# A change to a kernel

A Trainium2 kernel in Tile. Each change is traced through the code before it is run; then its result is given, and at the end why.

## The inputs

From the reference program:

~~~python
kernel_name = 'mk_gnn_preln_d1_gnn_r8_ca77dd'
_drawn_inputs = setup_inputs
def setup_inputs(seed: int=0):
    np.random.seed(seed)
    _w = jnp.asarray
    def _rec_inputs():
        import jax
        import jax.numpy as jnp
        _gk = jax.random.key(seed)
        x = -0.000202 + 1 * jax.random.normal(jax.random.fold_in(_gk, 1), (6250, 128), jnp.float32)
        src = jax.random.randint(jax.random.fold_in(_gk, 2), (200000,), 0, 6250, jnp.int32)
        dst = jnp.minimum((6250 * jax.random.uniform(jax.random.fold_in(_gk, 3), (200000,)) ** 2.0).astype(jnp.int32), 49999)
        _o = jnp.argsort(dst, stable=True)
        src = src[_o]
        dst = dst[_o]
        edge_attr_20 = jax.random.uniform(jax.random.fold_in(_gk, 11), (200000, 20), jnp.float32, 0.0, 1)
        edge_weight1 = jax.random.uniform(jax.random.fold_in(_gk, 13), (200000, 1), jnp.float32, 0.0, 1)
        return (x, src, dst, edge_attr_20, edge_weight1)
    x, src, dst, edge_attr_20, edge_weight1 = _rec_inputs()
    def _L0_gnn_setup():
        import jax, jax.numpy as jnp
        import numpy as np
        N_ATOMS = 6250
        N_PAIRS = 200000
        F = 128
        NF = 128
        RBF = 20
        LOG2 = float(np.log(2.0))
        def shifted_softplus(x):
            return jax.nn.softplus(x) - LOG2
        key = jax.random.key(seed)
        ks = jax.random.split(key, 12)
        inv = lambda n: 1.0 / np.sqrt(n)
        return {'atomic_embedding': jax.random.normal(ks[0], (N_ATOMS, F), jnp.float32), 'pair_indices': jax.random.randint(ks[1], (2, N_PAIRS), 0, N_ATOMS, jnp.int32), 'f_ij': jax.random.uniform(ks[2], (N_PAIRS, RBF), jnp.float32), 'f_ij_cutoff': jax.random.uniform(ks[3], (N_PAIRS, 1), jnp.float32), 'W_in': jax.random.normal(ks[4], (F, NF), jnp.float32) * inv(F), 'W_f1': jax.random.normal(ks[5], (RBF, NF), jnp.float32) * inv(RBF), 'b_f1': jnp.zeros((NF,), jnp.float32), 'W_f2': jax.random.normal(ks[6], (NF, NF), jnp.float32) * inv(NF), 'b_f2': jnp.zeros((NF,), jnp.float32), 'W_o1': jax.random.normal(ks[7], (NF, F), jnp.float32) * inv(NF), 'b_o1': jnp.zeros((F,), jnp.float32), 'W_o2': jax.random.normal(ks[8], (F, F), jnp.float32) * inv(F), 'b_o2': jnp.zeros((F,), jnp.float32)}
    _L0_gnn_all = _L0_gnn_setup()
    _L0_gnn_in = {k: v for k, v in _L0_gnn_all.items() if k in ('W_in', 'W_f1', 'b_f1', 'W_f2', 'b_f2', 'W_o1', 'b_o1', 'W_o2', 'b_o2')}
    del _L0_gnn_all
    return {'x': x, 'src': src, 'dst': dst, 'edge_attr_20': edge_attr_20, 'edge_weight1': edge_weight1, 'L0_gnn_W_in': _L0_gnn_in['W_in'], 'L0_gnn_W_f1': _L0_gnn_in['W_f1'], 'L0_gnn_b_f1': _L0_gnn_in['b_f1'], 'L0_gnn_W_f2': _L0_gnn_in['W_f2'], 'L0_gnn_b_f2': _L0_gnn_in['b_f2'], 'L0_gnn_W_o1': _L0_gnn_in['W_o1'], 'L0_gnn_b_o1': _L0_gnn_in['b_o1'], 'L0_gnn_W_o2': _L0_gnn_in['W_o2'], 'L0_gnn_b_o2': _L0_gnn_in['b_o2']}
def setup_inputs(seed=0):
    import zlib
    import numpy as np
    out = dict(_drawn_inputs(seed))
    spreads = {'L0_gnn_b_f1': (0.0, 0.1),
     'L0_gnn_b_f2': (0.0, 0.1),
     'L0_gnn_b_o1': (0.0, 0.1),
     'L0_gnn_b_o2': (0.0, 0.1)}
    factors = {}
    for name, (base, spread) in spreads.items():
        noise = np.random.default_rng([zlib.crc32(name.encode()), seed]).standard_normal(out[name].shape)
        drawn = base * np.exp(spread * noise) if base else spread * noise
        out[name] = jnp.asarray(drawn.astype(out[name].dtype))
    for name, factor in factors.items():
        out[name] = (out[name] * factor).astype(out[name].dtype)
    return out
~~~

## The kernel

This version passes the check below. Parts that the changes do not touch are left out, as marked.

~~~python
from contextlib import ExitStack
import concourse.bass as bass
import concourse.tile as tile
from concourse import mybir
from concourse._compat import with_exitstack
F32 = mybir.dt.float32
BF16 = mybir.dt.bfloat16
I32 = mybir.dt.int32
I16 = mybir.dt.int16
F16 = mybir.dt.float16
AF = mybir.ActivationFunctionType
ALU = mybir.AluOpType
AX = mybir.AxisListType
PSUM = bass.MemoryType.PSUM
DRAM = bass.MemoryType.DRAM
SP = mybir.EngineType.SP
EPS = 1e-5
P = 128
SC = 1024
SEG = 512
GRP = 16
CAP = 32
BCAP = 16
OVC = 128
SLOTS = GRP * BCAP + OVC
MPEARLY = (2, 4, 5, 7, 8, 10, 11, 13, 14)
MP0 = 16
MPGAPS = (2,)
MPEND = 1
RND = 8
RLAST = 2
RKQ = 8
ULAG = 7
UOFF = RND // 2
UFIRST = (18, 18, 16, 22)
AT = {
    "pm": (1, "D2"), "rem1": (2, "DM"), "rem2": (2, "DR"), "ext": (2, "AX"), "p0": (3, "PE2"), "p1": (3, "PE2"),
    "p2": (4, "PE1"), "p3": (4, "PE1"), "o0": (4, "A0"), "o1": (4, "A0"), "o2": (5, "L"), "o3": (5, "A0"), "rg0": (4, "A1"), "rg1": (5, "A1"),
    "over_pe": (1, "PE1"), "over_out": (1, "PE1"), "over_idx": (5, "DM"), "over_dg": (6, "L"), "over_row": (6, "PE2"),
    "over_eq": (1, "D0"), "over_sum": (8, "PE2"), "over_copy": (1, "A0"), "over_ji": (2, "DM"), "over_int": (3, "AX"),
    "so0": (-4, "D2"), "so1": (-2, "D2"), "so2": (-1, "DR"), "evac": (1, "DM"), "unit": (0, "PE2"), "rk_group": (-6, "DR"),
    "rk_local": (-2, "D2"), "rk_count": (-5, "PE2"), "rk_own": (-4, "D0"), "rk_over": (-2, "PE2"), "rk_slot": (-1, "D1"),
    "stat": (-1, "DR"), "rs0": (0, "AX"), "norm": (0, "D2"), "tp": (1, "PE2"), "relu": (2, "AE"), "mm": (2, "PE1"),
    "x1": (3, "L"), "rm": (3, "D0"), "x2": (3, "A2"), "x3": (4, "DR"), "fmax": (-4, "D2"), "f1": (0, "A1"),
    "f2": (0, "D2"), "f3": (1, "A2"), "f4": (1, "D2"), "l_eq": (1, "DM"), "l_count": (2, "PE2"), "l_dup": (1, "D0"),
    "l_scan": (1, "D1"), "l_before": (1, "PE2"), "l_index": (1, "D0"), "l_id": (2, "DR"), "l_place": (4, "PE2"),
    "l_take": (1, "D0"), "l_dg": (0, "AE"), "l_same": (1, "D0"), "l_sum": (1, "PE2"), "l_copy": (1, "L"),
    "l_ji": (1, "DM"), "l_int": (4, "L"),
}
UCLASS = 0
LSHIFT = 0
MAGIC = 12582912.0
BIG = 1024
SW = 16
LEARLY = 12
LLAG = 12
LASTLAG = 5
LCAP = 7
EQ_AT = (4, 0, 12, 8)
LZERO = (9, 11, 13, 41)
PW = 387
MW = 388
PREP_GAP = 9
TAIL_AHEAD = 5
WIN = 21
WSEG = 256
HB = 64
NR = 3 * WIN
NACC = 4
FPARTS = ((0, 3), (3, 2), (5, 1))
CQ = 16
EARLY_N = 256
ZMAX = 60.0
HALF_AT = 64
@with_exitstack
def tile_gnn(ctx: ExitStack, tc: tile.TileContext, x, fB, cT, srcT, srcr, srci, dstr, win_, wf1, wf2, bias, bo1c, wo1,
             wo2, consts, ident, cmap, out, n_edges):
    nc = tc.nc
    N = out.shape[0]
    NP = x.shape[0]
    NB, RB, BE = fB.shape
    EP = NB * BE
    KF = 6 * RB
    K1 = KF + 3
    FE = RB * BE // P
    NSC = EP // SC
    HALF = NSC // 2
    spread = big(NSC)
    NCH = -(-n_edges // P)
    NQ = -(-NCH // 4)
    NPT = NP // P
    groups = node_groups(NP)
    tgroups = [(g * 512, min(4, (NP - g * 512) // P)) for g in range(-(-NP // 512))]
    NG = len(groups)
    caps = base_caps(NP, NSC)
    ACC_R = NP + P
    GN = NP // GRP
    ZR = 10 if ACC_R % 10 == 0 else 1
    ZEARLY = 3
    K1_END, K2_END, K3_END = 0, 16, 100
    Z2, Z3 = range(ZR), range(14, 14 + 3 * ZR, 3)
    mpq = sorted_quads(NQ)
    mpi = {q: n for n, q in enumerate(mpq)}
    ulist = unit_list(mpq)
    units = {u[0] for u in ulist}
    mbufs = [max(len(qs) + sum(q > qs[-1] and q + 4 <= i for q in mpq) for i, s, n, qs in ulist if s // 2 == j)
             for j in range(2)]
    splain = [q for q in range(NQ) if q not in mpi]
    plain = {q: n for n, q in enumerate(splain)}
    NS = len(splain)
    SR = -(-NS // 2)
    LB, LE = listed(NS) if spread else (0, 0)
    CE = min(128, EP // P) if spread else EP // P
    CB = min(4 * NS + 64, EP // P) if spread else 0
    lend = splain[LE - 1] if LE else 0
    scat = [0] * (NQ + 60)
    for q in splain:
        scat[q + (2 if LB <= plain[q] < LE else 4)] += min(4, NCH - 4 * q)
    NW = -(-(LE - LB) // SW)
    LR = P * NW
    ZL = ACC_R // ZR // P
    wsize = [min(SW, LE - LB - SW * w) for w in range(NW)]
    wend = [splain[LB + SW * w + wsize[w] - 1] for w in range(NW)]
    wlag = [LLAG] * (NW - 1) + [LASTLAG]
    for w in range(NW):
        scat[wend[w] + wlag[w] + 4] += 1
    for q in mpq[1::2] + mpq[-1:] * (len(mpq) % 2):
        scat[q + 10] += 1
    RET = max(120, sum(scat) - 64)
    ret_at = min(i for i in range(len(scat)) if sum(scat[:i + 1]) >= RET)
    cp = ctx.enter_context(tc.tile_pool(name="cp", bufs=1))
    dp = ctx.enter_context(tc.tile_pool(name="dp", bufs=1, space=DRAM))
    pg = ctx.enter_context(tc.tile_pool(name="pg", bufs=2))
    edge = ctx.enter_context(ExitStack())
    ld = edge.enter_context(tc.tile_pool(name="ld", bufs=3))
    wk = edge.enter_context(tc.tile_pool(name="wk", bufs=2))
    sp_ = edge.enter_context(tc.tile_pool(name="sp", bufs=4))
    ps = edge.enter_context(tc.tile_pool(name="ps", bufs=2, space=PSUM))
    accs = []
    for k in range(NACC):
        a_ = dp.tile([ACC_R + LR, P], F32, name=f"acc{k}")
        accs.append(a_)
    tab = dp.tile([NP * 3, P], BF16, name="tab")
    reld = dp.tile([NSC, SC], BF16, name="reld")
    src16 = dp.tile([NSC, SC], I16, name="src16")
    fsd = dp.tile([NB, 3, RB * BE], BF16, name="fsd")
    dropd = dp.tile([P, EP // P], BF16, name="dropd")
    con = cp.tile([P, 16], F32, name="con")
    fmax = cp.tile([P, NB], F32, name="fmax")
    zcol = cp.tile([P, 4], F32, name="zcol")
    loads = {}
    st = {}
    fst = {}
    idt = cp.tile([P, P], F32, name="idt")
    win_sb = cp.tile([P, P], F32, name="win_sb")
    w1f = wk.tile([K1, P], F32, tag="a", name="w1f")
    w2 = cp.tile([P, P], F32, name="w2")
    bf = wk.tile([P, P], F32, tag="dg", name="bf", bufs=1)
    bo2b = cp.tile([P, P], F32, name="bo2b")
    bo1_sb = cp.tile([P, 1], F32, name="bo1_sb")
    nbo1 = cp.tile([P, 1], F32, name="nbo1")
    srcT_sb = cp.tile([P, EP // P], I16, name="srcT_sb")
    wo1_sb = cp.tile([P, P], F32, name="wo1_sb")
    wo2_sb = cp.tile([P, P], F32, name="wo2_sb")
    accT = cp.tile([P, NP], F32, name="accT")
    zero = cp.tile([P, ACC_R // ZR], F32, name="zero")
    wgtb = cp.tile([P, 1], BF16, name="wgtb")
    iotw = cp.tile([P, GN // 2 + SLOTS], F16, name="iot")
    iot = iotw[:, GN // 2:]
    tri = cp.tile([P, P], BF16, name="tri")
    unit2 = cp.tile([P, 2, P], BF16, name="unit2")
    trib = cp.tile([P, P], BF16, name="trib")
    iotp = cp.tile([P, SLOTS], F16, name="iotp")
    onesb = cp.tile([P, P], BF16, name="onesb")
    onesf = cp.tile([P, P], F32, name="onesf")
    dropT = cp.tile([P, EP // P], BF16, name="dropT")
    exts = []
    for i in range(2):
        ext_ = cp.tile([P, 4 * RKQ, 4], BF16, name=f"ext{i}")
        exts.append(ext_)
    mos = []
    for i in range(2):
        mo_ = cp.tile([P, PW + 1], BF16, name=f"mo{i}")
        mos.append(mo_)
    rowid = con[:, 0:1]
    wgt = con[:, 1:2]
    wgt2 = con[:, 2:3]
    trash = con[:, 3:4]
    half = con[:, 4:5]
    lane = con[:, 13:14]
    off = con[:, 14:15]
    def zero_piece(eng, k, j, parts=1):
        v = accs[k][:ACC_R].rearrange("(p t) f -> p (t f)", p=P).rearrange("p (r e) -> r p e", r=ZR)
        w = ACC_R // ZR // parts
        for h in range(parts):
            eng.dma_start(v[j][:, h * w:(h + 1) * w], zero[:, :w])
    def zero_list(k):
        for a in range(0, NW, ZL):
            b = min(a + ZL, NW)
            v = accs[k][ACC_R + P * a:ACC_R + P * b].rearrange("(p t) f -> p (t f)", p=P)
            nc.sync.dma_start(v, zero[:, :(b - a) * P])
    def rows(t, o, T):
        n = min(T, 2)
        return t[o:o + T * P, :].rearrange("(h p t) f -> p h (t f)", p=P, t=n)
    def wide(t, T):
        return t.rearrange("p (h t) f -> p h (t f)", t=min(T, 2))
    def nodes(t, o, T):
        return t[:, o:o + T * P].rearrange("f (h p t) -> f h t p", p=P, t=min(T, 2))
    def tiles(t, T):
        return t[:, :T].rearrange("f (h t) p -> f h t p", t=min(T, 2))
    pst = {}
    def xt_load(g):
        o, T = groups[g]
        t_ = ld.tile([P, 2, P], F32, tag="xt", name="xt", bufs=2)
        nc.sync.dma_start(wide(t_[:, :T], T), rows(x, o, T))
        pst["x", g] = t_
    def prep_stat(g):
        o, T = groups[g]
        bn = wk.tile([P, 4, 6], F32, tag="bn", name="bn", bufs=1)
        mv = wk.tile([P, 4, 2], F32, tag="mv", name="mv", bufs=1)
        for t in range(T):
            nc.vector.bn_stats(bn[:, t], pst["x", g][:, t])
        for t in range(T):
            nc.vector.bn_aggr(mv[:, t], bn[:, t])
        var = wk.tile([P, 4], F32, tag="var", name="var", bufs=1)
        nc.vector.tensor_scalar(var[:, :T], mv[:, :T, 1], EPS, None, op0=ALU.add)
        pst[g] = {"mv": mv, "var": var}
    def prep_rs0(g):
        T = groups[g][1]
        r0 = wk.tile([P, 4], F32, tag="r0", name="r0", bufs=1)
        nc.scalar.activation(r0[:, :T], pst[g]["var"][:, :T], AF.Ln)
        nc.scalar.activation(r0[:, :T], r0[:, :T], AF.Exp, scale=-0.5)
        pst[g]["r0"] = r0
    def prep_norm(g):
        o, T = groups[g]
        rs = wk.tile([P, 4], F32, tag="rs", name="rs", bufs=1)
        r0 = pst[g]["r0"]
        nc.vector.tensor_tensor(rs[:, :T], r0[:, :T], r0[:, :T], op=ALU.mult)
        nc.vector.tensor_tensor(rs[:, :T], rs[:, :T], pst[g]["var"][:, :T], op=ALU.mult)
        nc.vector.tensor_scalar(rs[:, :T], rs[:, :T], -0.5, 1.5, op0=ALU.mult, op1=ALU.add)
        nc.vector.tensor_tensor(rs[:, :T], rs[:, :T], r0[:, :T], op=ALU.mult)
        xn = wk.tile([P, 2, P], F32, tag="rm", name="xn", bufs=1)
        for t in range(T):
            nc.vector.tensor_scalar(xn[:, t], pst["x", g][:, t], pst[g]["mv"][:, t, 0:1], rs[:, t:t + 1],
                                    op0=ALU.subtract, op1=ALU.mult)
        pst[g]["xn"] = xn
    def prep_tp(g):
        T = groups[g][1]
        hps = ps.tile([P, 4, P], F32, tag="B", name="hps", bufs=4)
        for t in range(T):
            nc.tensor.transpose(hps[:, t, :], pst[g]["xn"][:, t, :], idt)
        pst[g]["hps"] = hps
    def prep_relu(g):
        T = groups[g][1]
        h = wk.tile([P, 2, P], F32, tag="h", name="h", bufs=1)
        nc.scalar.activation(h[:, :T], pst[g]["hps"][:, :T], AF.Relu)
        pst[g]["h"] = h
    def prep_mm(g):
        T = groups[g][1]
        xps = ps.tile([P, 4, P], F32, tag="B", name="xps", bufs=4)
        for t in range(T):
            nc.tensor.matmul(xps[:, t, :], pst[g]["h"][:, t, :], win_sb, start=True, stop=True)
        pst[g]["xs"] = xps
    def prep_x1(g):
        T = groups[g][1]
        x3 = wk.tile([P, 2, 3, P], BF16, tag="x3", name="x3", bufs=1)
        nc.scalar.copy(x3[:, :T, 0], pst[g]["xs"][:, :T])
# ... lines 268 to 273 left out
    def prep_x2(g):
        T = groups[g][1]
        nc.scalar.copy(pst[g]["x3"][:, :T, 1], pst[g]["rm"][:, :T])
# ... lines 277 to 291 left out
    def fb_1(b):
        f3 = wk.tile([P, 3, FE], BF16, tag="f3", name="f3", bufs=2)
        nc.scalar.copy(f3[:, 0], fst[b]["f"])
# ... lines 295 to 301 left out
    def fb_3(b):
        nc.scalar.copy(fst[b]["f3"][:, 1], fst[b]["fr"])
    def fb_4(b):
# ... lines 305 to 307 left out
        late["fb"] = fst.pop(b)["f"]
# ... lines 309 to 327 left out
        wn = ld.tile([P, 2, P], BF16, tag="wn", name="wn")
# ... lines 329 to 363 left out
    def plainq(q):
        return q not in mpi and not LB <= plain[q] < LE
    def s1_eq(q):
# ... lines 367 to 369 left out
        if n < min(LB, 10):
            o = EQ_AT[n // 3] * GN + n % 3 * SEG
# ... lines 372 to 384 left out
    def l_eq(k):
        n = 2 * k
        eq = wk.tile([P, 4, P, 2], BF16, tag="eql", name="eql", bufs=2)
        nc.vector.tensor_tensor(eq, sbs.pop(k).rearrange("p (b i t) -> p b i t", b=4, t=2),
# ... lines 389 to 391 left out
    def l_count(g):
        t = ps.tile([P, 512], F32, tag="B", name="lcnt", bufs=4)
        for k in range(2):
            eq = lst.pop(("eq", 2 * g + k))
# ... lines 396 to 398 left out
    def l_dup(w, g):
# ... lines 400 to 402 left out
        nc.vector.tensor_scalar(lst["dup", w][:, 16 * g:16 * g + 16], lst.pop(("cnt", gg))[:, :16], wgt2, None,
# ... lines 404 to 414 left out
    def l_before(w):
        t = ps.tile([P, 512], F32, tag="B", name="lpre", bufs=4)
        nc.tensor.matmul(t[:, 0:1], tri, lst.pop(("tot", w)), start=True, stop=True)
        lst["pre", w] = t
    def l_index(w):
        n0 = 4 * (LB + SW * w)
        n = 4 * wsize[w]
        dup, j, pre = lst.pop(("dup", w))[:, :n], lst.pop(("j", w)), lst.pop(("pre", w))[:, 0:1]
# ... lines 423 to 427 left out
        nc.vector.tensor_scalar(bad, row, float(P), None, op0=ALU.is_gt)
# ... lines 429 to 437 left out
    def l_id(w):
        n0 = 4 * (LB + SW * w)
        jd = lst.pop(("jd", w))
# ... lines 441 to 450 left out
    def l_place(w):
        t = ps.tile([P, 512], F32, tag="B", name="lid", bufs=4)
        oh, two = lst.pop(("oh", w)), lst.pop(("two", w))
# ... lines 454 to 457 left out
    def l_take(w):
        nc.vector.tensor_reduce(idl[:, w:w + 1], lst.pop(("lid", w))[:, 0:2], axis=AX.X, op=ALU.add)
# ... lines 460 to 465 left out
    def l_start(j):
        mp["L", j] = {"so": idl[:, j:j + 1]}
# ... lines 468 to 471 left out
    def l_same(j):
        eq = wk.tile([P, P], F32, tag="leq", name="leq", bufs=1)
        nc.vector.tensor_scalar(eq, mp["L", j].pop("row")[:, :P], idl[:, j:j + 1], None, op0=ALU.is_equal)
        mp["L", j]["eq"] = eq
    def l_sum(j):
        t = ps.tile([P, 512], F32, tag="B", name="lsum", bufs=4)
# ... lines 478 to 481 left out
    def l_copy(j):
        s = sp_.tile([P, 132], F32, tag="os", name="os", bufs=6)
        nc.scalar.copy(s[:, :P + 1], mp["L", j].pop("sum")[:, :P + 1])
# ... lines 485 to 494 left out
        wn = loads[q // 2][2]
# ... lines 496 to 515 left out
    def s2_m(q):
        if q in mpi:
# ... lines 518 to 530 left out
            pp = ps.tile([P, 2, 256], F32, tag="B", name="pp", bufs=4)
# ... lines 532 to 535 left out
    def s3_copy(q, h):
# ... lines 537 to 540 left out
        nc.scalar.copy(st[q]["s"][:, 2 * h:2 * h + 2, :129], st[q]["p"][h][:, :, :129])
# ... lines 542 to 580 left out
    mp = {}
    def rank_group(r):
# ... lines 583 to 586 left out
        nc.vector.tensor_scalar(srcf[:, :nc4], srcT_sb[:, o:o + nc4], float(GN // 2), None, op0=ALU.subtract)
        srcf = srcf[:, :nc4]
        cnt = wk.tile([P, 4 * RKQ], F32, tag="cnt", name="cnt", bufs=1)[:, :nc4]
        nc.vector.tensor_scalar(cnt, srcf, 1.0 / GN, 0.5 / GN, op0=ALU.mult, op1=ALU.add)
# ... lines 591 to 596 left out
    def rank_local(r):
        nc4 = rk[r]["n"]
        ext = exts[r % 2]
        nc.vector.scalar_tensor_tensor(ext[:, :nc4, 1], rk[r]["cnt"], float(-GN), rk[r]["srcf"], op0=ALU.mult,
                                       op1=ALU.add)
        nc.scalar.copy(ext[:, :nc4, 2], rk[r]["cnt"])
# ... lines 603 to 618 left out
    def rank_count(r):
        n = rk[r]["n"]
        t = ps.tile([P, 512], F32, tag="B", name="rkp", bufs=4)
        before_me(t[:, :n * GRP], rk[r]["G"].rearrange("p x g -> p (x g)"), GRP, 2, own=True)
        rk[r]["ps"] = t
    def rank_own(r):
        n = rk[r]["n"]
        rank = wk.tile([P, 4 * RKQ], F32, tag="rank", name="rank", bufs=1)[:, :n]
        nc.vector.tensor_reduce(rank, rk[r]["ps"][:, :n * GRP].rearrange("p (x g) -> p x g", g=GRP), axis=AX.X,
                                op=ALU.max)
        ov = wk.tile([P, 4 * RKQ], BF16, tag="ov", name="ov", bufs=1)[:, :n]
        nc.vector.tensor_scalar(ov, rank, float(BIG + BCAP), None, op0=ALU.is_ge)
        rk[r]["rank"], rk[r]["ov"] = rank, ov
    def rank_over(r):
        t = ps.tile([P, 512], F32, tag="B", name="rko", bufs=4)
        before_me(t[:, :rk[r]["n"]], rk[r]["ov"], 1, 8)
        rk[r]["po"] = t
    def rank_slot(r):
        n = rk[r]["n"]
        po = rk[r]["po"][:, :n]
        ov = rk[r]["ov"]
        a = wk.tile([P, 4 * RKQ], F32, tag="ra", name="ra", bufs=1)[:, :n]
        nc.vector.scalar_tensor_tensor(a, rk[r]["cnt"], float(BCAP), rk[r]["rank"], op0=ALU.mult, op1=ALU.add)
        t = wk.tile([P, 4 * RKQ], F32, tag="rt", name="rt", bufs=1)
        tn = t[:, :n]
        nc.vector.scalar_tensor_tensor(tn, po, float(BIG + GRP * BCAP), a, op0=ALU.add, op1=ALU.subtract)
        nc.vector.tensor_tensor(tn, tn, ov, op=ALU.mult)
        nc.vector.tensor_tensor(a, a, tn, op=ALU.add)
        nc.vector.scalar_tensor_tensor(tn, po, float(OVC), ov, op0=ALU.is_ge, op1=ALU.mult)
        pos = wk.tile([P, 4 * RKQ], F32, tag="pos", name="pos")
        nc.vector.scalar_tensor_tensor(pos[:, :n], tn, 4096.0, a, op0=ALU.mult, op1=ALU.add)
        o = 4 * (NS + RKQ * r)
        nc.vector.tensor_copy(dropT[:, o:o + n], tn)
        rk[r] = {"pos": pos, "ext": rk[r]["ext"]}
    def perm_oh(q):
        r, j = divmod(mpi[q], RKQ)
        pm = pg.tile([P, 4, SLOTS], BF16, tag="pm", name="pm")
        for c in range(4):
            nc.vector.tensor_scalar(pm[:, c], iotp, rk[r]["pos"][:, 4 * j + c:4 * j + c + 1], None,
                                    op0=ALU.is_equal)
        mp.setdefault(q, {})["pm"] = pm
    def high(t):
        return t.bitcast(BF16)[:, :, 1::2]
    def part_new(q):
        mp.setdefault(q, {})["pt"] = pg.tile([P, 4, MW], F32, tag="pt", name="pt", bufs=3)
        return mp[q]["pt"]
    def part_rem(q, k):
        pt = mp[q]["pt"]
        a = pt[:, :, (k - 1) * P:k * P]
        nc.vector.tensor_tensor(pt[:, :, k * P:(k + 1) * P], a, high(a), op=ALU.subtract)
        if k == 2:
            del st[q]
    def part_ext(q):
        r, j = divmod(mpi[q], RKQ)
        nc.scalar.copy(mp[q]["pt"][:, :, 3 * P:MW], rk[r]["ext"][:, 4 * j:4 * j + 4])
    def permute(q, k):
        h, s = divmod(k, 2)
        t = ps.tile([P, 512], F32, tag="B", name="pq", bufs=4)
        for c in (2 * h, 2 * h + 1):
            nc.tensor.matmul(t[:, :MW], mp[q]["pm"][:, c, s * P:(s + 1) * P], high(mp[q]["pt"][:, c:c + 1, :MW])[:, 0],
                             start=(c == 2 * h), stop=(c == 2 * h + 1))
        mp[q]["q", k] = t
    def perm_out(q, k):
        h, s = divmod(k, 2)
        if s == 0:
            mp[q]["sg", h] = wk.tile([P, 2, MW], BF16, tag="eq", name="sg", bufs=3)
        nc.scalar.copy(mp[q]["sg", h][:, s], mp[q].pop(("q", k))[:, :MW])
    def regroup(q, h):
        sg = mp[q].pop(("sg", h))
        for j in range(2):
            if h == 0:
                mp[q]["ms", j] = wk.tile([P, 2, MW], BF16, tag=f"ms{j}", name="mst", bufs=mbufs[j])
            nc.sync.dma_start(mp[q]["ms", j][h::2].rearrange("p s f -> p (s f)"),
                              sg[j * HB:(j + 1) * HB].rearrange("p s f -> p (s f)"))
    def over_pe(q):
        qs = mpq[mpi[q] // 2 * 2:mpi[q] + 1]
        t = ps.tile([P, 512], F32, tag="B", name="po", bufs=4)
        for p in qs:
            for c in range(4):
                nc.tensor.matmul(t[:, :PW], mp[p]["pm"][:, c, GRP * BCAP:], high(mp[p]["pt"][:, c:c + 1, :PW])[:, 0],
                                 start=(p == qs[0] and c == 0), stop=(p == q and c == 3))
        mp[q]["po"] = t
    def over_out(q):
        nc.scalar.copy(mos[mpi[q] // 2 % 2][:, :PW], mp[q].pop("po")[:, :PW])
    def over_idx(q):
        mo = mos[mpi[q] // 2 % 2]
        so = sp_.tile([P, 1], F32, tag="ovs", name="ovs", bufs=5)
        nc.vector.scalar_tensor_tensor(so, mo[:, PW - 1:PW], float(GN), mo[:, PW - 2:PW - 1], op0=ALU.mult, op1=ALU.add)
        mp[q]["so"] = so
    def over_dg(q):
        jd = sp_.tile([P, 2], F32, tag="ojd", name="ojd", bufs=5)
        nc.scalar.activation(jd[:, 0:1], mp[q]["so"], AF.Identity, bias=off)
        mp[q]["jd"] = jd
    def over_row(q):
        t = ps.tile([P, 512], F32, tag="B", name="orow", bufs=4)
        if q in mpi:
            mo = mos[mpi[q] // 2 % 2]
            for k in range(2):
                nc.tensor.matmul(t[:, :P], mo[:, PW - 2 + k:PW - 1 + k].to_broadcast([P, P]), unit2[:, k],
                                 start=(k == 0), stop=(k == 1))
        else:
            nc.tensor.matmul(t[:, :P], onesf, mp[q]["dg"], start=True, stop=True)
        mp[q]["row"] = t
    def over_eq(q):
        eq = wk.tile([P, P], BF16, tag="oeq", name="oeq", bufs=1)
        nc.vector.tensor_scalar(eq, mp[q].pop("row")[:, :P], mp[q]["so"], None, op0=ALU.is_equal)
        mp[q]["eq"] = eq
    def over_sum(q):
        t = ps.tile([P, 512], F32, tag="B", name="osum", bufs=4)
        mo = mos[mpi[q] // 2 % 2]
        nc.tensor.matmul(t[:, :P + 4], mp[q]["eq"], mo[:, 2 * P:], start=True, stop=False)
        nc.tensor.matmul(t[:, :P], mp[q]["eq"], mo[:, P:2 * P], start=False, stop=False)
        nc.tensor.matmul(t[:, :P], mp[q]["eq"], mo[:, :P], start=False, stop=True)
        mp[q]["sum"] = t
    def over_copy(q):
        s = sp_.tile([P, 132], F32, tag="os", name="os", bufs=6)
        nc.scalar.copy(s[:, :P + 4], mp[q].pop("sum")[:, :P + 4])
        mp[q]["os"] = s
    def over_ji(q):
        s, jd = mp[q]["os"], mp[q]["jd"]
        nc.vector.scalar_tensor_tensor(jd[:, 1:2], s[:, P + 3:P + 4], wgt2, jd[:, 0:1], op0=ALU.is_lt, op1=ALU.mult)
    def over_int(q):
        ji = sp_.tile([P, 1], I32, tag="oji", name="oji", bufs=5)
        nc.scalar.activation(ji, mp[q]["jd"][:, 1:2], AF.Identity, bias=trash)
        mp[q]["ji"] = ji
    def over_scatter(q):
        scatter(mp[q]["os"][:, :P], mp[q]["ji"][:, 0:1])
    def unit_oh(s, qs, h):
        for q in qs[h * len(qs) // 3:(h + 1) * len(qs) // 3]:
            so = wk.tile([P, GN], BF16, tag="so", name="so", bufs=RND + 2)
            w = mp[q]["ms", s // 2][:, s % 2].bitcast(F32)
            nc.vector.tensor_scalar(so, iotw[:, :GN], w[:, 3 * P // 2:3 * P // 2 + 1], None, op0=ALU.is_equal)
            mp[q]["oh", s] = so
    un = {}
    def unit_pe(s, qs, half):
        if half == 0:
            un[s] = []
            for g in range(4):
                t = ps.tile([P, 512], F32, tag="B", name="un", bufs=4)
                un[s].append(t)
        ts = un[s]
        n = (len(qs) + 1) // 2
        for q in qs[n:] if half else qs[:n]:
            for k in range(3):
                for g in range(4):
                    v = slice(g * CAP, (g + 1) * CAP)
                    nc.tensor.matmul(ts[g][:, :GN], mp[q]["ms", s // 2][v, s % 2, k * P:(k + 1) * P], mp[q]["oh", s][v],
                                     start=(q == qs[0] and k == 0), stop=(q == qs[-1] and k == 2))
    def unit(s, qs, i):
        unit_pe(s, qs, 0)
        if first <= i < NQ:
            s2_pe_x(i)
        unit_pe(s, qs, 1)
    def unit_evac(s, n):
        for g, t in enumerate(un.pop(s)):
            o = (8 * (s % 2) + 4 * (s // 2) + g) * GN
            v = accT[:, o:o + GN]
            if n == 0:
                nc.vector.tensor_copy(v, t[:, :GN])
            else:
                nc.vector.tensor_tensor(v, t[:, :GN], v, op=ALU.add)
    def s3_scatter(q):
        if q in mpi:
            return
        if plainq(q):
            for c in range(nchunks(q)):
                scatter(st[q]["s"][:, c, :P], st[q]["ji"][:, c:c + 1])
        else:
            w, k = divmod(plain[q] - LB, SW)
            for c in range(nchunks(q)):
                scatter(st[q]["m"][:, c, :P], lst["ji", w][:, 4 * k + c:4 * k + c + 1], l_base(w) + P)
        del st[q]
    idx = {}
    late = {}
    def load_idx(s, lo, hi, tag, **kw):
        dst_sb = pg.tile([HALF, hi - lo], I32, tag=tag, name="dst_sb", **kw)
        nc.sync.dma_start(dst_sb, dstr[s * HALF:(s + 1) * HALF, lo:hi])
        idx[s, lo] = dst_sb
    def c_load(b):
        n = min(4 * CQ, EP // P - 4 * CQ * b)
        t_ = ld.tile([P, 4 * CQ], F32, tag="cb", name="cb", bufs=2)
        nc.sync.dma_start(t_[:, :n], cT[:, 4 * CQ * b:4 * CQ * b + n])
        late["c", b] = t_
    def src_cols(a, b):
        t_ = wk.tile([P, b - a], I32, tag="lm", name="srci", bufs=2)
        nc.sync.dma_start(t_, srcT[:, a:b])
        late["srci", a] = t_
    def src_narrow(a, b, eng):
        eng.tensor_copy(srcT_sb[:, a:b], late["srci", a])
    def src_rows(tag, cast_tag):
        src_i = pg.tile([SR, SC], I32, tag=tag, name="src_i")
        nc.sync.dma_start(src_i, srci[:SR, :])
        late["src_i"] = src_i, cast_tag
    def src_cast(eng):
        src_i, tag = late.pop("src_i")
        s16 = pg.tile([SR, SC], I16, tag=tag, name="s16", bufs=3)
        eng.tensor_copy(s16, src_i)
        nc.sync.dma_start(src16[:SR, :], s16)
    with tc.manual_schedule():
        nc.scalar.preload_act_table_set("natural_log_exp_and_others")
        nc.gpsimd.memset(zero, 0.0)
        nc.gpsimd.iota(iotw, pattern=[[1, GN // 2 + SLOTS]], base=-(GN // 2), channel_multiplier=0, allow_small_or_imprecise_dtypes=True)
        fts = []
        for i in range(2):
            ft_ = cp.tile([P, 2 * SC], BF16, name=f"ft{i}")
            fts.append(ft_)
            nc.gpsimd.memset(ft_[96:P, :], 1.0)
        for j in range(ZEARLY):
            zero_piece(nc.gpsimd, 0, j)
        xt_load(0)
        nc.scalar.dma_start(con, consts)
        fb_load(0)
        nc.scalar.dma_start(idt, ident)
# ... lines 832 to 919 left out
        def consts_later():
# ... lines 921 to 924 left out
            nc.vector.tensor_scalar(unit2[:, 1], iot[:, :P], lane, float(GN), op0=ALU.is_equal, op1=ALU.mult)
            for mo_ in mos:
                nc.vector.tensor_copy(mo_[:, PW:PW + 1], wgt)
            nc.vector.tensor_scalar(iotl, iotw[:, GN // 2:GN // 2 + P + LCAP], float(LCAP - 1), None, op0=ALU.subtract)
# ... lines 929 to 940 left out
        def put(name, base, fn, *a, busy=()):
            d, point = AT[name]
            i = max(clear(base + d, busy) if busy else base + d, 0)
            at(i, point, fn, *a)
            return i
        def run(i, point):
            for fn, a in hooks.pop((i, point), []):
# ... lines 948 to 990 left out
        for b in range(1, NB):
            t0 = 2
            if b > 1:
                t0 = next(t for t in sorted(range(8 * b - 16, 8 * b - 6), key=lambda t: (abs(t - 8 * b + 8), t))
                          if t + 1 in mpi and t + 1 not in units)
# ... lines 996 to 1004 left out
        busy = units | {prep_start(g) + k for g in range(1, NG) for k in range(5)}
        mid = clear(NQ // 2, busy, 2) - 6 if spread else 0
# ... lines 1007 to 1015 left out
            bps = ps.tile([P, 4, P], F32, tag="B", name="bps", bufs=4)
# ... lines 1017 to 1027 left out
            t_ = ps.tile([P, 512], F32, tag="B", name="gps", bufs=4)
# ... lines 1029 to 1037 left out
            t_ = ps.tile([P, 512], F32, tag="B", name="lps", bufs=4)
# ... lines 1039 to 1049 left out
            tp = ps.tile([P, 4, P], F32, tag="B", name="rtp", bufs=4)
# ... lines 1051 to 1074 left out
        if spread:
            k = clear(mid + 9, busy, 2)
# ... lines 1077 to 1079 left out
            k = clear(NQ - 1, busy, 2)
# ... lines 1081 to 1097 left out
            at(mpq[-1] + (10 if g < 10 else 7) + g, "D2", x_bias, g)
        r0_at = 0
        for g in range(len(tgroups)):
            i = clear(max(r0_at + 1, ret_at + 12), units)
            r0_at = i
            at(i - 2, "L", r0_load, g)
            at(i, "PE2", r0_tp, g)
            at(i + 1, "D0", r0_add, g)
        for r in range(1 if min(2, NQ) and spread else 0, -(-len(mpq) // RKQ)):
            i = mpq[RKQ * r]
            early = i < 8
            i = max(i, 4)
            put("rk_group", i, rank_group, r)
            put("rk_local", i, rank_local, r)
            k = put("rk_count", i, rank_count, r, busy=units)
            k = max(k + 1, i + AT["rk_own"][0])
            at(k, AT["rk_own"][1], rank_own, r)
            k = clear(max(k, i + AT["rk_over"][0]), units)
            at(k, AT["rk_over"][1], rank_over, r)
            k = max(k + 1, i + AT["rk_slot"][0])
            assert k <= i + 1
            at(k, AT["rk_slot"][1], rank_slot, r)
        for k in range(1, -(-NS // 2)):
            if not LB <= 2 * k < LE:
                at(max(0, splain[2 * k] - 4), "L", sb_load, k)
        for w in range(NW):
            for g in range(wsize[w] // 4):
                n = LB + SW * (w - 1) + 4 * g - LSHIFT
                i = splain[n] + 2 if w else 7 + 3 * g
                while w and (i not in mpi or i in units):
                    i -= 1
                for k in range(2):
                    kk = (LB + SW * w + 4 * g) // 2 + k
                    at(max(0, i + k - 2), "L", sb_load, kk)
                    put("l_eq", i + k, l_eq, kk)
                i = put("l_count", i, l_count, (LB + SW * w) // 4 + g, busy=units)
                k = put("l_dup", i, l_dup, w, g)
            i = put("l_scan", i, l_scan, w)
            i = put("l_before", i - 1, l_before, w, busy=units)
            put("l_index", i, l_index, w)
            assert i + 1 <= splain[LB + SW * w] + 1
            put("l_id", i, l_id, w)
            i = put("l_place", i, l_place, w, busy=units)
            put("l_take", i, l_take, w)
            i = clear(max(wend[w] + wlag[w], ulist[-1][0] + 1 if w == NW - 1 else 0), units)
            at(i, "L", l_start, w)
            put("l_dg", i, l_dg, w)
            at(i, "PE2", over_row, ("L", w))
            put("l_same", i, l_same, w)
            k = clear(i + AT["l_sum"][0], units)
            at(k - 1, "L", l_load, w)
            at(k, AT["l_sum"][1], l_sum, w)
            put("l_copy", k, l_copy, w)
            put("l_ji", k, l_ji, w)
            k = put("l_int", k, over_int, ("L", w))
            at(k, "S", over_scatter, ("L", w))
        if LE:
            for k in range(NACC):
                at(LZERO[k], "L", zero_list, k)
        for q in mpq:
            put("pm", q, perm_oh, q)
            put("rem1", q, part_rem, q, 1)
            put("rem2", q, part_rem, q, 2)
            put("ext", q, part_ext, q)
            if q + 4 in units:
                for s in range(4):
                    at(q + 3, "PE2", permute, q, s)
                for s in range(4):
                    at(q + 3, "PE2", perm_out, q, s)
                for h in range(2):
                    at(q + 4, "L", regroup, q, h)
            else:
                for s in range(4):
                    put(f"p{s}", q, permute, q, s)
                    put(f"o{s}", q, perm_out, q, s)
                for h in range(2):
                    put(f"rg{h}", q, regroup, q, h)
            if mpi[q] % 2 or q == mpq[-1]:
                k = mpq[mpi[q] + 1] if mpi[q] + 1 < len(mpq) else q + 3
                put("over_pe", k, over_pe, q)
                put("over_out", k, over_out, q)
                put("over_idx", q, over_idx, q)
                put("over_dg", q, over_dg, q)
                k = put("over_row", q, over_row, q, busy=units)
                put("over_eq", k, over_eq, q)
                k = put("over_sum", q, over_sum, q, busy=units)
                put("over_copy", k, over_copy, q)
                put("over_ji", k, over_ji, q)
                k = put("over_int", k, over_int, q)
                at(k, "S", over_scatter, q)
        last = mpq[-1]
        for k, (i, s, n, qs) in enumerate(ulist):
            for h in range(3):
                d, point = AT[f"so{h}"]
                at(max(i + d, ulist[k - 1][0] if k else 0), point, unit_oh, s, qs, h)
            put("unit", i, unit, s, qs, i)
            put("evac", i, unit_evac, s, n)
        banked = (prep_tp, prep_mm, rank_count, rank_over, permute, over_pe, over_row, over_sum, late_bias, r0_tp,
                  l_count, l_sum, l_before, l_place)
        full = {-1: False}
        r0_end = r0_at
        first = min(2, NQ) if spread else 0
        for q in range(first):
            s1_pe(q)
            s1_exp(q)
            s1_ln(q)
            s1_oh(q)
        for q in range(first):
            s2_pe_x(q)
            s2_pe_w(q)
            s2_copy(q)
        consts_late()
        if first and mpq:
            rank_group(0)
            rank_local(0)
        for q in range(first):
            s2_m(q)
        if first and mpq:
            rank_count(0)
        for q in range(first):
            s1_eq(q)
        if first and mpq:
            rank_own(0)
        for q in range(first):
            s3_pe(q)
            s3_copy(q, 0)
            s3_copy(q, 1)
            s3_idx(q)
            s3_ji(q)
            s3_scatter(q)
        if first and mpq:
            rank_over(0)
            rank_slot(0)
        s1_pe(first)
        for i in range(max(NQ + 7, last + 22, r0_end + 2, lend + 24)):
            if i % 2 == 0 and i // 2 + 2 <= (NQ - 1) // 2:
                load_sc(i // 2 + 2)
            run(i, "L")
            run(i, "D0")
            if first <= i < NQ:
                s1_oh(i)
            run(i, "D1")
            if first <= i - 1 < NQ:
                s1_eq(i - 1)
            run(i, "PE0")
            if first <= i - 1 < NQ and i - 1 not in units:
                s2_pe_x(i - 1)
            if first <= i and i + 1 < NQ:
                s1_pe(i + 1)
            if first <= i - 1 < NQ:
                s2_pe_w(i - 1)
            run(i, "PEZ")
            if first <= i < NQ:
                s1_exp(i)
                run(i, "AE")
                s1_ln(i)
            else:
                run(i, "AE")
            if first <= i - 3 < NQ and not full[i - 1]:
                s3_copy(i - 3, 0)
                s3_copy(i - 3, 1)
            run(i, "A0")
            if first <= i - 4 < NQ:
                s3_ji(i - 4)
            run(i, "A1")
            if first <= i - 1 < NQ:
                s2_copy(i - 1)
            run(i, "AX")
            run(i, "DM")
# ... lines 1267 to 1283 left out
            if first <= i - 2 < NQ and i - 2 not in mpi and not plainq(i - 2):
# ... lines 1285 to 1304 left out
    with tc.For_i(0, redo, 1):
# ... lines 1306 to 1313 left out
        with tc.For_i(0, trips, 1) as ci:
# ... lines 1315 to 1367 left out
            pp = ps.tile([P, 132], F32, tag="B", name="fpp", bufs=4)
            nc.tensor.matmul(pp[:, :129], eq, m[:, :129], start=True, stop=True)
            s = wk.tile([P, P], F32, bufs=1, tag="dg", name="fs")
            nc.scalar.copy(s, pp[:, :P])
# ... lines 1372 to 1475 left out
def sorted_quads(nq):
    qs, q = [e for e in MPEARLY if e < nq - MPEND], MP0
# ... lines 1478 to 1481 left out
def unit_rounds(qs, a):
    out = [qs[:a]] if a else []
    n = max(1, (len(qs) - a + RND - 1 - RLAST) // RND)
    return out + [qs[a + RND * r:a + RND * (r + 1)] for r in range(n - 1)] + [qs[a + RND * (n - 1):]]
UCLASSES = (lambda i, g: i in g and i - 3 not in g, lambda i, g: i in g, lambda i, g: i not in g,
            lambda i, g: True, lambda i, g: i not in g and i - 3 not in g)
def unit_list(qs):
# ... lines 1489 to 1491 left out
    for j in range(2):
        rounds = unit_rounds(qs, UOFF * j)
        for n, m in enumerate(rounds):
            if m:
                last = n == len(rounds) - 1
                step = 2 if last else min(RND // 2, (rounds[n + 1][-1] - m[-1]) / 2)
# ... lines 1498 to 1510 left out
def clear(i, busy, n=1):
    while any(i + k in busy for k in range(n)):
# ... lines 1513 to 1519 left out
def prep_start(g):
    busy = unit_its(sorted_quads(4 * PREP_GAP * (g + 8)))
    return clear(7 + PREP_GAP * (g - 1), busy, 2) - 1
# ... lines 1523 to 1542 left out
    be = 4 * SC
# ... lines 1544 to 1614 left out
~~~

## The check

Each version is built for the chip and then run in the instruction-level simulator with its race detector on. The run must end, and the outputs must be finite and agree with the reference within bounds. A version can fail by a data race, a semaphore race, a deadlock, NaN or inf, wrong values, a read of memory that it has not written, or a refusal by the build. The simulator fills memory that was never written with NaN and refuses most reads of bytes that still belong to an earlier tile. Tile gives a tile its slot at its first write; tiles of one tag take their slots in the order in which the code first writes them, while other ready work may be reordered; a deadlock over slots is found when the kernel is built.

## Change 1, to the kernel above

~~~diff
--- before.py
+++ after.py
@@ -1178,9 +1178,10 @@
                 put("over_out", k, over_out, q)
                 put("over_idx", q, over_idx, q)
                 put("over_dg", q, over_dg, q)
-                k = put("over_row", q, over_row, q, busy=units)
+                e = int(q < MP0)
+                k = put("over_row", q - e, over_row, q, busy=units)
                 put("over_eq", k, over_eq, q)
-                k = put("over_sum", q, over_sum, q, busy=units)
+                k = put("over_sum", q - e, over_sum, q, busy=units)
                 put("over_copy", k, over_copy, q)
                 put("over_ji", k, over_ji, q)
                 k = put("over_int", k, over_int, q)
~~~

### Trace

1. One hunk, in the loop over `mpq`. `e` is 1 for `q < 16`. `over_row` moves from base+6 to base+5, and `over_sum` from base+8 to base+7, both still passed through `clear(..., units)`. `over_eq`, `over_copy`, `over_ji`, `over_int` and the scatter follow the returned `k`. Touched: PSUM tag `B` (4 banks), `oeq`, `os`, `ojd`, `oji`, `ovs`, `mos`, and the scatter order into `accs`. Shapes and indices stay.

2. Which trips change? The block runs for odd `mpi[q]` or the last `q`. `MPEARLY` gives 2,4,5,7,8,10,11,13,14 with indices 0..8, so q = 4, 7, 10, 13. The first `q` from 16 on has index 9 and `e` = 0.

3. Is `mo` written before the earlier `over_row`? `over_out` sits at `mpq[mpi[q]+1] + 1`: 6, 9, 12, 15. `over_row` is now at 9, 12, 15, 18 before `clear`. Each read comes at least three iterations after the write. The next use of the same `mos` half is two pairs later: for q=4 it is q=10, written at 12, while the last read, `over_sum`, now falls at 11. Formerly that read was at 12. The read now comes before that write.

4. `over_eq` reads `mp[q]["so"]`. `over_idx` makes it at q+5, point DM. `over_eq` is at k+1, point D0, so q+6 at the earliest. Python creates `so` first, and VectorE has the write before the read in program order, with the dependency tracked. `over_row` itself takes the `mo` branch for `q in mpi`, so it needs neither `so` nor `dg`.

5. Can `over_sum` run before `over_eq`? For q = 4, 7, 10: rows 9, 12, 15; eq 10, 13, 16; sums 11, 14, 17. This holds if those iterations are not busy. One push by a unit gives row q+6, eq q+7 at D0, sum q+7 at PE2; the passing `AT` pattern for `l_dup`/`l_count` shows D0 at the start of an iteration, and the printed loop runs D0 second. Only two adjacent units at q+5 and q+6 would break it, by a missing `"eq"` key.

6. Are 18 and 19 both units, for q=13? `UFIRST` is (18,18,16,22), and `UCLASS` 0 asks `i in g and i - 3 not in g`. 16 fails this since 13 is in `mpq`. From 16 on, `MPGAPS = (2,)` reads as a step of two: 16, 18, 20. Then 19 is not in the set. If 18 is a unit, row is 19, eq 20, sum 20 or later: still ordered. The bodies of `sorted_quads` and `unit_list` are partly left out, so this is strong rather than complete.

7. `over_dg` (q+6, L) writes `jd[:,0:1]`; `over_ji` comes at k+2, at least q+9. `over_copy` is at k+1 and precedes it. `over_int` at k+3 precedes its scatter. No name is read early.

8. Could tag `B` deadlock? Iteration 9 holds p2/p3 of q=5, `over_pe` of q=7, `rank_count` of r=1 (14-5=9), possibly `l_count`, and now `over_row`: six tiles for four banks. The last can wait for `perm_out` 2 at 10 L on ScalarE, which depends on the earlier p2 matmuls. Iteration 12 formerly held p2/p3 of 8, `over_pe` of 10, `rank_over`, `l_count` and `over_sum` of 4; now `over_row` of 7 replaces `over_sum`. The same load of six is met.

9. Iteration 11 gains `over_sum` beside p2/p3 of 7 and p0/p1 of 8. `over_sum` of q=4 is appended before p0 of q=8. The fifth tile, p1, waits for p2 of 7, freed at 12 L. Quad 9 may add two `pp` tiles, whose copies move when `full`; the lines that place `s3_pe` are left out. If the `pp` tiles precede the hooks, their copies free two banks and no cycle follows. This is the remaining risk. `over_sum` is in `banked`, as `permute` is.

10. Scatter order: q=4 scatters at 14 instead of 15. `Z2` ends by 9, and `Z3` matters only for the fourth accumulator, whose limit `K3_END = 100` appears far later. The body of `scatter` is left out. For the quads with `e` = 1, `scat[q + 10]` now matches the nominal q+10 exactly. `os` has 6 slots and `oji` 5, so shifting by one is harmless.

11. Weighing: data order holds in every traced trip. The riskiest new access is `over_sum` at 11, 14 and 17 taking a `B` bank among permutes, closed as far as printed by `o2` at 5,"L". The forecast is a pass, with a bank-slot deadlock as the main alternative.

Verdict before the run: it passes the check (chance of passing: 74 in 100).

### Result

The version deadlocked.

~~~text
DeadlockException: Deadlock detected!
Tile pq_1635 (needed by I-1636, InstMatmult from kernel.py::678) is waiting for a slot of tag 'B' of pool 'ps' (bufs=4); all of that tag's slots are held by osum_1631, pq_1616, pq_1619, xps_1613.
Tile wn_1662 (needed by I-1668, InstDMACopy from kernel.py::335) is waiting for a slot of tag 'wn' (without tag= or offset=, a tile's tag is its name) of pool 'ld' (bufs=3); all of that tag's slots are held by wn_1105, wn_1293, wn_1496.
If the tiles on a line above must be live at the same time, raise bufs= for their tag or give some of them another tag.
  line 1612, in kernel: with tile.TileContext(nc) as tc:
~~~

## Trying a fix

`pq_1635` finds tag `B` full: `xps_1613`, `pq_1616`, `pq_1619`, `osum_1631`. This matches iteration 17: `prep_mm` of group 2, p2 and p3 of quad 13, then, by the changed `over_sum` line, the sum of quad 10 (10-1+8). If 18 is a unit, as `UFIRST` suggests, quad 14 puts four `permute` and four `perm_out` calls at 17, "PE2". One free bank suffices, since each `perm_out` frees it. The sum takes it, and its `over_copy`, like the copies of the other three, comes at 18, behind those `perm_out` calls on ScalarE: a cycle. Before, the sum was cleared from 18 to 19. `wn_1662` is likely a consequence. The repair tried here keeps quad 10's early sum out of the iteration before a unit. Adding a bank is no small option, and the early row can stay.

~~~diff
--- before.py
+++ after.py
@@ -1182,4 +1182,5 @@
                 k = put("over_row", q - e, over_row, q, busy=units)
                 put("over_eq", k, over_eq, q)
+                e = int(e and q + AT["over_sum"][0] not in units)
                 k = put("over_sum", q - e, over_sum, q, busy=units)
                 put("over_copy", k, over_copy, q)
~~~

Quad 10 has q+8 = 18 in `units`, so its sum returns to 19 while its row stays at 15. Iteration 17 again leaves one bank for quad 14's chain. Quads 4 and 7 keep their early sums. `over_eq` still precedes every sum. The remaining risk is a second full set of banks at iteration 20, where quad 13's sum may now fall, since the quads and units there are in left-out lines. Chance of passing: 80 in 100.

The patched version passed the check.

The pass bears out that the sum placed before a unit closed the cycle. That 18 is a unit, and that 12 and 15 are not, was read from `UFIRST`, since the body of `unit_list` is left out. The patch cures the fault for the check; the patched version was not run on a chip. It gives up quad 10's early sum. Registering that sum after quad 14's `perm_out` calls might serve as well, but was not tried.

## Why change 1 failed

The rule is that a waiting tile may depend only on releases that come earlier, in their own engine's order, than any instruction that itself needs the waiting tile. ScalarE runs its queue in order, and the code puts the `perm_out` calls of a quad with `q + 4 in units` ahead of the next iteration's copies. Before the change, one slot stayed free for the chain of `permute` and `perm_out`.

On a chip. The build stops while the instructions are being ordered, so no program exists and nothing reaches a chip.

The trace in hindsight. Step 9 reached the right kind of crowding, but at iteration 11, where quad 8 is not followed by a unit at 12. There the wait is harmless, and the patched version keeps that early sum and passes. The step did not carry the count to 17, where the printed `prep_start` and `AT` add `prep_mm` of group 2 as a further claim.

Nor did it use the branch `if q + 4 in units`, which moves all four copies of quad 14 into the iteration of its permutes, although step 6 had considered that 18 may be a unit. Step 11 then closed the risk with `o2` at `5,"L"`, an iteration after the new claim and behind those copies on ScalarE. The data-order steps, 3 to 7, are not contradicted by the runs.

To carry over. When a hook that takes a PSUM tile moves to another iteration of a manual schedule, list every tile of that tag claimed there, in registration order, with the iteration and point that evacuates each, and take the branches that bundle work before a busy iteration. If the claims exceed `bufs`, follow each release through its own engine's queue, and check that nothing ahead of it there needs the waiting tile, before calling the wait harmless.
